# A change to a kernel

A Trainium2 kernel in Tile for eight cores. Each change is traced through the code before it is run; then its result is given, and at the end why.

## The inputs

From the reference program:

~~~python
kernel_name = 'mk_vit_tower_d1_tok_img1024_r4_1e751f'
~~~

The reference program's inputs, by name, type and shape, before any split over the cores:

~~~text
x: bfloat16 [2, 1, 1024, 256]
L0_tok_W1: bfloat16 [256, 128]
L0_tok_b1: bfloat16 [128]
L0_tok_W2: bfloat16 [128, 1]
L0_tok_b2: bfloat16 [1]
L0_attn_W_kv: bfloat16 [256, 64]
L0_attn_g_kv: bfloat16 [64]
L0_attn_W_kdec: bfloat16 [64, 256]
L0_attn_W_vdec: bfloat16 [64, 256]
L0_attn_W_q: bfloat16 [256, 128]
L0_attn_W_qdec: bfloat16 [128, 256]
L0_attn_W_krope: bfloat16 [256, 512]
L0_attn_W_qrope: bfloat16 [128, 512]
L0_attn_W_o: bfloat16 [256, 256]
L0_ffn_gate_weight: bfloat16 [8, 256]
L0_ffn_gate_up_proj: bfloat16 [8, 512, 256]
L0_ffn_down_proj: bfloat16 [8, 256, 256]
L0_ffn_similarity_matrix: bfloat16 [8, 8]
~~~

## The kernel

This version passes the check below.

~~~python
import numpy as np
import concourse.bass as bass
from concourse import mybir
BF = mybir.dt.bfloat16
F32 = mybir.dt.float32
U32 = mybir.dt.uint32
ALU = mybir.AluOpType
ACT = mybir.ActivationFunctionType
ENG = mybir.EngineType
AX = mybir.AxisListType
GROUPS = [list(range(8))]
def input_shard_spec():
    heads = ("core_b", "hbm")
    every = ("core_a", "core_b", "hbm")
    return {
        "x": ("core_a", None, None, None),
        "L0_attn_W_kdec": (None, heads),
        "L0_attn_W_vdec": (None, heads),
        "L0_attn_W_qdec": (None, heads),
        "L0_attn_W_krope": (None, heads),
        "L0_attn_W_qrope": (None, heads),
        "L0_ffn_gate_up_proj": (every, None, None),
        "L0_ffn_down_proj": (every, None, None),
    }
def _rope_table():
    inv = 1.0 / 10000.0 ** (np.arange(0, 32, 2, dtype=np.float32) / 32)
    fr = np.outer(np.arange(1024, dtype=np.float32), inv)
    emb = np.concatenate([fr, fr], -1)
    cos = np.tile(np.cos(emb).T, (4, 1))
    sin = np.tile(np.sin(emb).T, (4, 1))
    return np.stack([cos, sin], 1).astype(np.float32)
def _pair_perms():
    p = np.zeros((128, 2, 2, 128), np.float32)
    for h in range(4):
        for d in range(32):
            dst = 64 * (h % 2) + d
            p[32 * h + d, h // 2, 0, dst] = 1.0
            if d < 16:
                p[32 * h + d + 16, h // 2, 1, dst] = -1.0
            else:
                p[32 * h + d - 16, h // 2, 1, dst] = 1.0
    return p.reshape(128, 512)
def drain(*gens):
    for g in gens:
        for _ in g:
            pass
def chain(*gens):
    for g in gens:
        yield from g
def weave(main, bg, n=1):
    for _ in main:
        for _ in range(n):
            next(bg, None)
def kernel(tc, ins, outs):
    import ml_dtypes
    nc = tc.nc
    out = outs[0]
    x = ins["x"]
    SC = float(48.0 ** -0.5)
    eye = np.eye(128, dtype=np.float32)
    blk = np.kron(np.eye(2), np.ones((64, 64))).astype(np.float32)
    tri = -1.0e30 * np.tril(np.ones((128, 128), np.float32), -1)
    cb = np.concatenate([eye, blk, tri, _pair_perms()], 1).astype(ml_dtypes.bfloat16)
    cb_d = nc.inline_tensor(cb, name="consts_bf")
    cs_d = nc.inline_tensor(_rope_table().astype(ml_dtypes.bfloat16), name="rope_cs")
    cf = np.concatenate([eye, np.tile(np.arange(8, dtype=np.float32), (128, 1))], 1)
    cf_d = nc.inline_tensor(cf.astype(np.float32), name="consts_f32")
    bm = np.zeros((2, 128, 2), np.float32)
    bm[0, :, 0] = 1.0
    bm[1, :, 1] = 1.0
    bm_d = nc.inline_tensor(bm, name="batch_mask")
    with (
        tc.sbuf_pool(name="cst", bufs=1) as cst,
        tc.sbuf_pool(name="per", bufs=1) as per,
        tc.sbuf_pool(name="wrk", bufs=2) as wrk,
        tc.sbuf_pool(name="pp", bufs=4) as pp,
        tc.psum_pool(name="ps_s", bufs=2) as ps_s,
        tc.psum_pool(name="ps_o", bufs=1) as ps_o,
        tc.psum_pool(name="ps_m", bufs=3) as ps_m,
    ):
        def mtile(shape, dt=F32):
            return ps_m.tile(shape, dt, name="m", tag="m")
        def stile():
            return ps_s.tile([128, 2, 512], F32, name="s", tag="s")
        nc.scalar.preload_act_table_set("natural_log_exp_and_others")
        xs = [per.tile([128, 4, 256], BF, name=f"xs{c}") for c in range(2)]
        def load_x(c, lo, n, eng):
            r0 = c * 512 + lo * 128
            eng.dma_start(out=xs[c][:, lo:lo + n, :],
                          in_=x[0, 0, r0:r0 + 128 * n, :].rearrange("(t p) d -> p t d", p=128))
        load_x(0, 0, 2, nc.sync)
        cbt = cst.tile([128, 896], BF, name="cbt")
        nc.scalar.dma_start(out=cbt[:, 0:384], in_=cb_d[:, 0:384])
        load_x(0, 2, 2, nc.sync)
        idb, blkones, trim = cbt[:, 0:128], cbt[:, 128:256], cbt[:, 256:384]
        perm = cbt[:, 384:896].rearrange("p (a b m) -> p a b m", a=2, b=2)
        w_q = cst.tile([128, 2, 128], BF, name="w_q")
        nc.scalar.dma_start(out=w_q[:], in_=ins["L0_attn_W_q"][:, :].rearrange("(k p) f -> p k f", p=128))
        w_kv = cst.tile([128, 2, 64], BF, name="w_kv")
        nc.sync.dma_start(out=w_kv[:], in_=ins["L0_attn_W_kv"][:, :].rearrange("(k p) f -> p k f", p=128))
        w_kr = cst.tile([128, 2, 128], BF, name="w_kr")
        nc.scalar.dma_start(out=w_kr[:], in_=ins["L0_attn_W_krope"][:, :].rearrange("(k p) f -> p k f", p=128))
        w_qr = cst.tile([128, 128], BF, name="w_qr")
        nc.sync.dma_start(out=w_qr[:], in_=ins["L0_attn_W_qrope"][:, :])
        cs = [cst.tile([128, 2, 512], BF, name=f"cs{c}") for c in range(2)]
        nc.scalar.dma_start(out=cs[0][:], in_=cs_d[:, :, 0:512])
        nc.sync.dma_start(out=cbt[:, 384:896], in_=cb_d[:, 384:896])
        w_kd0 = cst.tile([64, 64], BF, name="w_kd0")
        nc.gpsimd.dma_start(out=w_kd0[:], in_=ins["L0_attn_W_kdec"][:, :])
        w_qd0 = cst.tile([128, 64], BF, name="w_qd0")
        nc.gpsimd.dma_start(out=w_qd0[:], in_=ins["L0_attn_W_qdec"][:, :])
        gkv0 = cst.tile([128, 1], BF, name="gkv0")
        for hf in range(2):
            nc.gpsimd.dma_start(out=gkv0[64 * hf:64 * hf + 64, :], in_=ins["L0_attn_g_kv"][:].rearrange("(p o) -> p o", o=1))
        w_vd = cst.tile([64, 64], BF, name="w_vd")
        nc.gpsimd.dma_start(out=w_vd[:], in_=ins["L0_attn_W_vdec"][:, :])
        load_x(1, 0, 4, nc.sync)
        nc.sync.dma_start(out=cs[1][:], in_=cs_d[:, :, 512:1024])
        wgu = per.tile([128, 4, 256], BF, name="wgu")
        nc.sync.dma_start(out=wgu[:], in_=ins["L0_ffn_gate_up_proj"][0].rearrange("(t p) h -> p t h", p=128))
        wdn = per.tile([128, 2, 256], BF, name="wdn")
        nc.sync.dma_start(out=wdn[:], in_=ins["L0_ffn_down_proj"][0].rearrange("(t p) f -> p t f", p=128))
        gw = cst.tile([8, 256], BF, name="gw")
        nc.sync.dma_start(out=gw[:], in_=ins["L0_ffn_gate_weight"][:, :])
        pid = nc.sync.partition_id()
        bmask = cst.tile([128, 2], F32, name="bmask")
        nc.sync.dma_start(out=bmask[:], in_=bm_d[bass.ds(pid // 4, 1), :, :].rearrange("o p b -> (o p) b"))
        w_o = cst.tile([128, 2, 256], BF, name="w_o")
        nc.sync.dma_start(out=w_o[:], in_=ins["L0_attn_W_o"][:, :].rearrange("(k p) f -> p k f", p=128))
        xres = []
        for c in range(2):
            t = per.tile([128, 256], BF, name=f"xres{c}")
            nc.sync.dma_start(out=t[:], in_=x[0, 0, bass.ds((pid % 4) * 128 + c * 512, 128), :])
            xres.append(t)
        cft = cst.tile([128, 136], F32, name="cft")
        nc.sync.dma_start(out=cft[:], in_=cf_d[:, :])
        idf, iota8 = cft[:, 0:128], cft[:, 128:136]
        sim0 = cst.tile([8, 8], BF, name="sim0")
        nc.sync.dma_start(out=sim0[:], in_=ins["L0_ffn_similarity_matrix"][:, :])
        w_kd = cst.tile([64, 2, 2, 64], BF, name="w_kd")
        w_qd = cst.tile([128, 2, 2, 64], BF, name="w_qd")
        V = [per.tile([128, 4, 4, 17], BF, name=f"V{c}") for c in range(2)]
        KH = [per.tile([128, 4, 512], BF, name=f"KH{c}") for c in range(2)]
        zb = cst.tile([128, 512], BF, name="zb")
        nc.vector.memset(zb[:], 0.0)
        nc.vector.memset(w_kd[:], 0.0)
        nc.vector.memset(w_qd[:], 0.0)
        for v in V:
            nc.vector.memset(v[:, :, :, 16:17], 1.0)
        eps5 = cst.tile([128, 1], F32, name="eps5")
        nc.vector.memset(eps5[:], 1e-5)
        eps6 = cst.tile([128, 1], F32, name="eps6")
        nc.vector.memset(eps6[:], 1e-6)
        ones_f = cst.tile([128, 128], F32, name="ones_f")
        nc.vector.memset(ones_f[:], 1.0)
        e_base = cst.tile([128, 8], F32, name="e_base")
        nc.gpsimd.memset(e_base[:], float(np.e))
        mhalf = cst.tile([128, 1], F32, name="mhalf")
        nc.gpsimd.memset(mhalf[:], -0.5)
        nc.gpsimd.tensor_copy(w_kd[:, :, :, 32:48], w_kd0[:].rearrange("p (a b s) -> p a b s", a=2, b=2))
        nc.gpsimd.tensor_copy(w_qd[:, :, :, 32:48], w_qd0[:].rearrange("p (a b s) -> p a b s", a=2, b=2))
        for hh in range(2):
            nc.vector.memset(KH[0][64 - 64 * hh:128 - 64 * hh, hh::2, :], 0.0)
        gkv = cst.tile([128, 1], F32, name="gkv")
        nc.gpsimd.tensor_copy(gkv[:], gkv0[:])
        for hh in range(2):
            nc.gpsimd.memset(KH[1][64 - 64 * hh:128 - 64 * hh, hh::2, :], 0.0)
        wall = per.tile([128, 8, 1536], BF, name="wall")
        gateT = cst.tile([128, 2, 8], F32, name="gateT")
        gsum = cst.tile([128, 8], F32, name="gsum")
        idm = cst.tile([128, 2, 128], BF, name="idm")
        K1 = cst.tile([8, 8], F32, name="K1")
        K2 = cst.tile([8, 8], F32, name="K2")
        mine = per.tile([128, 1536], BF, name="wmine")
        def expert_t(n):
            tp = mtile([128, 512], BF)
            for t in range(4):
                if n < 2:
                    src = wgu[:, t, 128 * n:128 * n + 128]
                else:
                    src = wdn[:, t % 2, 128 * (t // 2):128 * (t // 2) + 128]
                nc.tensor.transpose(tp[:, 128 * t:128 * t + 128], src, idb)
            nc.scalar.copy(mine[:, 512 * n:512 * n + 512], tp[:])
            if n < 2:
                return
            with tc.collective(replica_groups=GROUPS, shared_outs=[wall[:]], sems=1) as cc:
                (sem,) = cc.sems
                inc = cc.remote_dma_broadcast_einops(wall[:], mine[:], remote_sem=sem, repeat="R p f -> S p R f")
                cc.wait_inc(sem, inc, acquire=[wall[:]])
        def experts():
            gt = mtile([128, 2, 8], BF)
            for k in range(2):
                nc.tensor.transpose(gt[:, k, :], gw[:, 128 * k:128 * k + 128], idb[0:8, 0:8])
            nc.vector.tensor_copy(gateT[:], gt[:])
            for b in range(2):
                nc.vector.tensor_scalar(idm[:, b, :], idb, bmask[:, b:b + 1], None, op0=ALU.mult)
            yield
            gp = mtile([128, 8])
            for k in range(2):
                nc.tensor.matmul(gp[:], lhsT=ones_f[:], rhs=gateT[:, k, :], start=(k == 0), stop=(k == 1))
            nc.vector.tensor_scalar(gsum[:], gp[:], -1.0, None, op0=ALU.mult)
            simf = cst.tile([8, 8], F32, name="simf")
            nc.vector.tensor_copy(simf[:], sim0[:])
            nc.vector.scalar_tensor_tensor(K1[:], simf[:], 0.7, simf[:], op0=ALU.is_ge, op1=ALU.mult)
            noti = cst.tile([8, 8], F32, name="noti")
            nc.vector.tensor_scalar(noti[:], idf[0:8, 0:8], -1.0, 1.0, op0=ALU.mult, op1=ALU.add)
            nc.vector.tensor_tensor(K1[:], K1[:], noti[:], op=ALU.mult)
            nc.vector.scalar_tensor_tensor(K1[:], idf[0:8, 0:8], 1.0e30, K1[:], op0=ALU.mult, op1=ALU.add)
            nc.vector.tensor_scalar(K2[:], idf[0:8, 0:8], 0.1, None, op0=ALU.mult)
            yield
        QP = [[per.tile([128, 512], BF, name=f"QP{c}{hp}") for hp in range(2)] for c in range(2)]
        def warm(n, cols=512):
            t = ps_o.tile([128, 512], F32, name="o", tag="o")
            for _ in range(n):
                nc.tensor.matmul(t[:, 0:cols], lhsT=zb[:, 0:128], rhs=zb[:, 0:cols], start=True, stop=True)
        class PhaseA:
            def __init__(self, c):
                self.c = c
                self.pr = {}
                for nm, shp, dt in (("st", [128, 4, 6], F32), ("mv", [128, 4, 2], F32), ("lv", [128, 4], F32),
                                    ("rs", [128, 4], F32), ("xn", [128, 4, 256], BF), ("xnT", [128, 2, 512], BF)):
                    setattr(self, nm, wrk.tile(shp, dt, name=nm))
            def stats(self, hf):
                for t in (2 * hf, 2 * hf + 1):
                    nc.vector.bn_stats(self.st[:, t, :], xs[self.c][:, t, :])
                    nc.vector.bn_aggr(self.mv[:, t, :], self.st[:, t, :])
            def rstd(self, hf, n=2):
                ts = slice(2 * hf, 2 * hf + n)
                nc.scalar.activation(self.lv[:, ts], self.mv[:, ts, 1], ACT.Ln, bias=eps5[:])
                nc.scalar.activation(self.rs[:, ts], self.lv[:, ts], ACT.Exp, scale=-0.5)
            def norm(self, hf, eng):
                for tt in (2 * hf, 2 * hf + 1):
                    eng.tensor_scalar(self.xn[:, tt, :], xs[self.c][:, tt, :], self.mv[:, tt, 0:1],
                                            self.rs[:, tt:tt + 1], op0=ALU.subtract, op1=ALU.mult)
            def trans(self, hf, act):
                tp = mtile([128, 2, 256], BF)
                for t in range(2):
                    for k in range(2):
                        nc.tensor.transpose(tp[:, k, 128 * t:128 * t + 128],
                                            self.xn[:, 2 * hf + t, 128 * k:128 * k + 128], idb)
                dst = self.xnT[:, :, 256 * hf:256 * hf + 256]
                if act:
                    nc.scalar.copy(dst, tp[:])
                else:
                    nc.vector.tensor_copy(dst, tp[:])
            def qc_mm(self):
                self.qcp = mtile([128, 512])
                for k in range(2):
                    nc.tensor.matmul(self.qcp[:], lhsT=w_q[:, k, :], rhs=self.xnT[:, k, :], start=(k == 0), stop=(k == 1))
            def qc_ev(self, act):
                self.qc = wrk.tile([128, 512], BF, name="qc")
                (nc.scalar.copy if act else nc.vector.tensor_copy)(self.qc[:], self.qcp[:])
            def kv_mm(self):
                self.kvp = mtile([128, 256])
                for hf in range(2):
                    for k in range(2):
                        nc.tensor.matmul(self.kvp[64 * hf:64 * hf + 64, :], lhsT=w_kv[:, k, :],
                                         rhs=self.xnT[:, k, 256 * hf:256 * hf + 256], start=(k == 0), stop=(k == 1))
            def kv_sq(self):
                self.sq = wrk.tile([128, 256], BF, name="sq")
                nc.scalar.activation(self.sq[:], self.kvp[:], ACT.Square)
            def ss_mm(self):
                self.ssp = mtile([128, 256])
                nc.tensor.matmul(self.ssp[:], lhsT=blkones, rhs=self.sq[:], start=True, stop=True)
            def kv_rms(self):
                lkv = wrk.tile([128, 256], F32, name="lkv")
                nc.scalar.activation(lkv[:], self.ssp[:], ACT.Ln, scale=1.0 / 64, bias=eps6[:])
                self.rkv = wrk.tile([128, 256], F32, name="rkv")
                nc.scalar.activation(self.rkv[:], lkv[:], ACT.Exp, scale=-0.5)
            def kv_norm(self):
                self.kvn = wrk.tile([64, 512], BF, name="kvn")
                for hf in range(2):
                    hs = slice(64 * hf, 64 * hf + 64)
                    nc.vector.scalar_tensor_tensor(self.kvn[:, 256 * hf:256 * hf + 256], self.kvp[hs, :],
                                                   gkv[hs, 0:1], self.rkv[hs, :], op0=ALU.mult, op1=ALU.mult)
            def rope_mm(self, name, a=None):
                a = mtile([128, 512])[:] if a is None else a
                ops = [(w_qr[:], self.qc[:])] if name == "q" else [(w_kr[:, k, :], self.xnT[:, k, :]) for k in range(2)]
                for i, (w, r) in enumerate(ops):
                    nc.tensor.matmul(a, lhsT=w, rhs=r, start=(i == 0), stop=(i == len(ops) - 1))
                setattr(self, "a" + name, a)
            def rope_t(self, name):
                t = wrk.tile([128, 2, 512], BF, name="t" + name)
                nc.vector.tensor_tensor(t[:], getattr(self, "a" + name).unsqueeze(1).broadcast_to([128, 2, 512]),
                                        cs[self.c][:], op=ALU.mult)
                setattr(self, "t" + name, t)
            def pair_mm(self, name, hp, dst=None):
                wc = (w_qd if name == "q" else w_kd)[:, hp].rearrange("p b s -> p (b s)")
                rc = (self.qc if name == "q" else self.kvn)[:]
                t = getattr(self, "t" + name)
                pr = mtile([128, 512])[:] if dst is None else dst
                for s in range(2):
                    nc.tensor.matmul(pr, lhsT=perm[:, hp, s, :], rhs=t[:, s, :], start=(s == 0), stop=False)
                nc.tensor.matmul(pr, lhsT=wc, rhs=rc, start=False, stop=True)
                self.pr[name, hp] = pr
            def pair_ev(self, name, hp, act):
                pr = self.pr[name, hp]
                ev = nc.scalar.copy if act else nc.vector.tensor_copy
                if name == "q":
                    ev(QP[self.c][hp][:], pr)
                else:
                    for hh in range(2):
                        hs = slice(64 * hh, 64 * hh + 64)
                        ev(KH[self.c][hs, 2 * hp + hh, :], pr[hs, :])
            def pair(self, name, hp, act, dst):
                self.pair_mm(name, hp, dst)
                self.pair_ev(name, hp, act)
            def vals(self, act):
                vp = mtile([128, 4, 64])
                for t in range(4):
                    nc.tensor.matmul(vp[:, t, :], lhsT=self.kvn[:, 128 * t:128 * t + 128], rhs=w_vd[:], start=True, stop=True)
                (nc.scalar.copy if act else nc.vector.tensor_copy)(
                    V[self.c][:, :, :, 0:16], vp[:].rearrange("p t (h s) -> p t h s", h=4))
        def phase_a0(A, B):
            A.stats(0)
            A.rstd(0)
            A.stats(1)
            A.rstd(1)
            A.norm(0, nc.vector)
            A.trans(0, True)
            A.norm(1, nc.vector)
            warm(2)
            A.trans(1, False)
            warm(3)
            sa, sb = stile()[:, 0, :], stile()[:, 0, :]
            A.kv_mm()
            A.rope_mm("k", sa)
            A.qc_mm()
            B.stats(0)
            A.kv_sq()
            A.qc_ev(True)
            A.ss_mm()
            A.rope_mm("q", sb)
            A.kv_rms()
            A.rope_t("k")
            for k in range(2):
                expert_t(k)
            warm(2)
            A.kv_norm()
            A.rope_t("q")
            sa = stile()[:, 0, :]
            A.pair_mm("k", 0)
            A.pair_ev("k", 0, True)
            A.pair_mm("k", 1, sa)
            A.pair_ev("k", 1, True)
            expert_t(2)
            sb = stile()[:, 0, :]
            A.pair_mm("q", 0)
            A.pair_mm("q", 1, sb)
            A.pair_ev("q", 0, False)
            A.pair_ev("q", 1, False)
            A.vals(True)
            B.stats(1)
            B.rstd(0, 4)
        def phase_a1(B):
            B.norm(0, nc.vector)
            B.norm(1, nc.vector)
            yield
            B.trans(0, False)
            B.trans(1, False)
            yield
            B.kv_mm()
            B.qc_mm()
            yield
            B.qc_ev(False)
            B.kv_sq()
            yield
            B.rope_mm("q")
            B.ss_mm()
            yield
            B.rope_t("q")
            yield
            B.kv_rms()
            B.kv_norm()
            yield
            B.pair_mm("q", 0)
            B.pair_mm("q", 1)
            yield
            B.pair_ev("q", 0, True)
            B.pair_ev("q", 1, False)
            yield
            B.rope_mm("k")
            yield
            B.rope_t("k")
            yield
            yield
            for hp in range(2):
                B.pair_mm("k", hp)
                yield
                B.pair_ev("k", hp, False)
            B.vals(False)
            yield
        rcv = [per.tile([128, 8, 64], BF, name=f"rcv{c}") for c in range(2)]
        def attn(c):
            o = ps_o.tile([128, 16, 17], F32, name="o", tag="o")
            nk = 4 * (c + 1)
            units = [(i, hp) for i in range(nk) for hp in range(2)]
            offs = lambda i: 128 * (i % 4) if i // 4 == c else 0
            ss = {}
            def scores(u):
                i, hp = units[u]
                ci, ti, off = i // 4, i % 4, offs(i)
                s = stile()
                for hh in range(2):
                    diag = ci == c
                    if diag:
                        nc.tensor.matmul(s[:, hh, off:off + 128], lhsT=idb, rhs=trim, start=True, stop=False,
                                         skip_group_check=True)
                    nc.tensor.matmul(s[:, hh, off:512], lhsT=KH[ci][:, 2 * hp + hh, 128 * ti:128 * ti + 128],
                                     rhs=QP[c][hp][:, off:512], start=not diag, stop=True, skip_group_check=True)
                ss[u] = s
            scores(0)
            scores(1)
            for u, (i, hp) in enumerate(units):
                ci, ti, off = i // 4, i % 4, offs(i)
                s = ss.pop(u)
                p = pp.tile([128, 2, 512], BF, name="p", tag="p")
                nc.scalar.activation(p[:, :, off:512], s[:, :, off:512], ACT.Exp, scale=SC)
                if u + 2 < len(units):
                    scores(u + 2)
                for qt in range(off // 128, 4):
                    for hh in range(2):
                        h = 2 * hp + hh
                        nc.tensor.matmul(o[:, 4 * qt + h, :], lhsT=p[:, hh, 128 * qt:128 * qt + 128],
                                         rhs=V[ci][:, ti, h, :], start=(u == 0 and qt == 0 and hh == 0),
                                         stop=(i == nk - 1), skip_group_check=True)
                yield
            attn_o[c] = o
        attn_o = {}
        def send_o(c):
            o = attn_o[c]
            rcp = wrk.tile([128, 16], F32, name="rcp")
            nc.vector.reciprocal(rcp[:], o[:, :, 16])
            snd = per.tile([128, 8, 64], BF, name=f"snd{c}")
            for b in range(2):
                nc.vector.tensor_tensor(
                    snd[:, 4 * b:4 * b + 4, :].rearrange("p t (h d) -> p (t h) d", h=4), o[:, :, 0:16],
                    rcp[:].unsqueeze(2).broadcast_to([128, 16, 16]), op=ALU.mult)
            with tc.collective(replica_groups=GROUPS, shared_outs=[rcv[c][:]], sems=1) as cc:
                (sem,) = cc.sems
                inc = cc.remote_dma_broadcast_einops(rcv[c][:], snd[:], remote_sem=sem, rearrange="R p S f -> S p R f")
                cc.wait_inc(sem, inc, acquire=[rcv[c][:]])
        hres = [per.tile([128, 256], F32, name=f"h{g}") for g in range(2)]
        xT = [per.tile([128, 2, 128], BF, name=f"x2T{g}") for g in range(2)]
        oh1 = [per.tile([128, 8], F32, name=f"oh{g}") for g in range(2)]
        aT = [per.tile([8, 128], F32, name=f"aT{g}") for g in range(2)]
        keep = {}
        def post(g):
            tp = mtile([128, 2, 128])
            for k in range(2):
                for b in range(2):
                    nc.tensor.matmul(tp[:, k, :], lhsT=rcv[g][:, 4 * b + 2 * k:4 * b + 2 * k + 2, :].rearrange("p r f -> p (r f)"),
                                     rhs=idm[:, b, :], start=(b == 0), stop=(b == 1))
            attT = wrk.tile([128, 2, 128], BF, name="attT")
            nc.vector.tensor_copy(attT[:], tp[:])
            yield
            op = mtile([128, 256])
            nc.tensor.matmul(op[:], lhsT=idb, rhs=xres[g][:], start=True, stop=False)
            for k in range(2):
                nc.tensor.matmul(op[:], lhsT=attT[:, k, :], rhs=w_o[:, k, :], start=False, stop=(k == 1))
            hp_ = mtile([128, 2, 128])
            for m in range(2):
                ms = slice(128 * m, 128 * m + 128)
                nc.tensor.matmul(hp_[:, m, :], lhsT=xres[g][:, ms], rhs=idb, start=True, stop=False)
                for k in range(2):
                    nc.tensor.matmul(hp_[:, m, :], lhsT=w_o[:, k, ms], rhs=attT[:, k, :], start=False, stop=(k == 1))
            st = wrk.tile([128, 6], F32, name="st2")
            mv = wrk.tile([128, 2], F32, name="mv2")
            nc.vector.bn_stats(st[:], op[:])
            nc.vector.bn_aggr(mv[:], st[:])
            ve = wrk.tile([128, 1], F32, name="ve")
            nc.vector.tensor_scalar(ve[:], mv[:, 1:2], 1e-5, None, op0=ALU.add)
            rs = wrk.tile([128, 1], F32, name="rs2")
            nc.gpsimd.tensor_tensor(rs[:], ve[:], mhalf[:], op=ALU.pow)
            hT = wrk.tile([128, 2, 128], F32, name="hT")
            nc.vector.tensor_copy(hT[:], hp_[:])
            yield
            yield
            lp = mtile([128, 8])
            for k in range(2):
                nc.tensor.matmul(lp[:], lhsT=hT[:, k, :], rhs=gateT[:, k, :], start=(k == 0), stop=(k == 1))
            xn = wrk.tile([128, 256], BF, name="xn2")
            nc.vector.tensor_scalar(xn[:], op[:], mv[:, 0:1], rs[:], op0=ALU.subtract, op1=ALU.mult)
            yield
            nc.scalar.copy(hres[g][:], op[:])
            xp = mtile([128, 2, 128], BF)
            for k in range(2):
                nc.tensor.transpose(xp[:, k, :], xn[:, 128 * k:128 * k + 128], idb)
            nc.vector.tensor_copy(xT[g][:], xp[:])
            yield
            lg = wrk.tile([128, 8], F32, name="lg")
            nc.vector.scalar_tensor_tensor(lg[:], gsum[:], mv[:, 0:1], lp[:], op0=ALU.mult, op1=ALU.add)
            m8 = wrk.tile([128, 8], F32, name="m8")
            i8 = wrk.tile([128, 8], U32, name="i8")
            nc.vector.max(m8[:], lg[:])
            nc.vector.max_index(i8[:], m8[:], lg[:])
            idx = wrk.tile([128, 2], F32, name="idx")
            nc.vector.tensor_copy(idx[:], i8[:, 0:2])
            nc.vector.tensor_scalar(oh1[g][:], iota8, idx[:, 0:1], None, op0=ALU.is_equal)
            keep[g] = (m8, idx, rs)
            yield
        def weights(g):
            m8, idx, rs = keep[g]
            dm = wrk.tile([128, 8], F32, name="dm")
            nc.vector.tensor_scalar(dm[:], m8[:], m8[:, 0:1], rs[:, 0:1], op0=ALU.subtract, op1=ALU.mult)
            ex = wrk.tile([128, 8], F32, name="ex")
            if g == 0:
                yield
                nc.scalar.activation(ex[:], dm[:], ACT.Exp)
            else:
                nc.gpsimd.tensor_tensor(ex[:], e_base[:], dm[:], op=ALU.pow)
            yield
            sm = wrk.tile([128, 1], F32, name="sm")
            nc.vector.reduce_sum(sm[:], ex[:], axis=AX.X)
            s2 = wrk.tile([128, 1], F32, name="s2")
            nc.vector.tensor_tensor(s2[:], ex[:, 0:1], ex[:, 1:2], op=ALU.add)
            dn = wrk.tile([128, 1], F32, name="dn")
            nc.vector.scalar_tensor_tensor(dn[:], sm[:], 1e-12, s2[:], op0=ALU.mult, op1=ALU.max)
            rd = wrk.tile([128, 1], F32, name="rd")
            nc.vector.reciprocal(rd[:], dn[:])
            w2 = wrk.tile([128, 2], F32, name="w2")
            nc.vector.tensor_scalar(w2[:], ex[:, 0:2], rd[:, 0:1], None, op0=ALU.mult)
            a2 = wrk.tile([128, 8], F32, name="a2")
            nc.vector.tensor_scalar(a2[:], iota8, idx[:, 1:2], w2[:, 1:2], op0=ALU.is_equal, op1=ALU.mult)
            a = wrk.tile([128, 8], F32, name="a")
            nc.vector.scalar_tensor_tensor(a[:], oh1[g][:], w2[:, 0:1], a2[:], op0=ALU.mult, op1=ALU.add)
            ap_ = mtile([8, 128])
            nc.tensor.transpose(ap_[:], a[:], idf)
            nc.vector.tensor_copy(aT[g][:], ap_[:])
            yield
        call = per.tile([8, 8, 8], F32, name="call")
        R = per.tile([8, 8], F32, name="Rmap")
        def counts():
            cp = mtile([8, 8])
            for g in range(2):
                nc.tensor.matmul(cp[:], lhsT=ones_f[:, 0:8], rhs=oh1[g][:], start=(g == 0), stop=(g == 1))
            cnt = per.tile([8, 8], F32, name="cnt")
            nc.vector.tensor_copy(cnt[:], cp[:])
            with tc.collective(replica_groups=GROUPS, shared_outs=[call[:]], sems=1) as cc:
                (sem,) = cc.sems
                inc = cc.remote_dma_broadcast_einops(call[:], cnt[:], remote_sem=sem, repeat="R p f -> S p R f")
                cc.wait_inc(sem, inc, acquire=[call[:]])
            yield
        def reroute():
            tot = wrk.tile([8, 8], F32, name="tot")
            nc.vector.reduce_sum(tot[:], call[:].rearrange("p r f -> p f r"), axis=AX.X)
            sm = wrk.tile([8, 8], F32, name="simm")
            nc.vector.scalar_tensor_tensor(sm[:], tot[:], 0.5, K1[:], op0=ALU.is_gt, op1=ALU.mult)
            nc.vector.tensor_tensor(sm[:], sm[:], K2[:], op=ALU.add)
            b8 = wrk.tile([8, 8], F32, name="b8")
            bi = wrk.tile([8, 8], U32, name="bi")
            nc.vector.max(b8[:], sm[:])
            nc.vector.max_index(bi[:], b8[:], sm[:])
            bj = wrk.tile([8, 1], F32, name="bj")
            nc.vector.tensor_copy(bj[:], bi[:, 0:1])
            nc.vector.tensor_scalar(R[:], iota8[0:8, :], bj[:, 0:1], None, op0=ALU.is_equal)
            yield
        cw = [per.tile([128, 8], BF, name=f"cw{g}") for g in range(2)]
        def combine_w(g):
            cp = mtile([128, 8])
            nc.tensor.matmul(cp[:], lhsT=aT[g][:], rhs=R[:], start=True, stop=True)
            nc.vector.tensor_copy(cw[g][:], cp[:])
            yield
        class Moe:
            def __init__(self, g, ys):
                self.g, self.ys, self.t, self.hm, self.yp, self.sg = g, ys, {}, {}, {}, {}
            def gu(self, j):
                t = self.t[j] = stile()
                for ee in range(2):
                    for ft in range(4):
                        for k in range(2):
                            c0 = 512 * k + 128 * ft
                            nc.tensor.matmul(t[:, ee, 128 * ft:128 * ft + 128], lhsT=wall[:, 2 * j + ee, c0:c0 + 128],
                                             rhs=xT[self.g][:, k, :], start=(k == 0), stop=(k == 1))
            def act(self, j):
                self.sg[j] = wrk.tile([128, 2, 256], BF, name="sg")
                nc.scalar.activation(self.sg[j][:], self.t[j][:, :, 0:256], ACT.Silu)
            def mul(self, j):
                self.hm[j] = wrk.tile([128, 2, 256], BF, name="hm")
                nc.vector.tensor_tensor(self.hm[j][:], self.sg[j][:], self.t[j][:, :, 256:512], op=ALU.mult)
            def down(self, j):
                yp = self.yp[j] = mtile([128, 2, 256])
                for ee in range(2):
                    for kf in range(2):
                        c0 = 1024 + 256 * kf
                        nc.tensor.matmul(yp[:, ee, :], lhsT=self.hm[j][:, ee, 128 * kf:128 * kf + 128],
                                         rhs=wall[:, 2 * j + ee, c0:c0 + 256], start=(kf == 0), stop=(kf == 1))
            def save(self, j):
                nc.scalar.copy(self.ys[:, 2 * j:2 * j + 2, :], self.yp[j][:])
        def finish(g, ob):
            oall = per.tile([128, 8, 256], BF, name=f"oall{g}")
            with tc.collective(replica_groups=GROUPS, shared_outs=[oall[:]], sems=1) as cc:
                (sem,) = cc.sems
                inc = cc.remote_dma_broadcast_einops(oall[:], ob[:], remote_sem=sem, repeat="R p f -> S p R f")
                cc.wait_inc(sem, inc, acquire=[oall[:]])
            ov = out[:, :, :].rearrange("b (c j p) d -> c p b j d", c=2, p=128)[g]
            iv = oall[:].rearrange("p (b j) d -> p b j d", b=2)
            for b, eng in ((0, nc.sync), (1, nc.scalar if g == 1 else nc.sync)):
                eng.dma_start(out=ov[:, b], in_=iv[:, b])
        ys0 = per.tile([128, 8, 256], BF, name="ys0")
        ys1 = per.tile([128, 8, 256], BF, name="ys1")
        ob = [per.tile([128, 256], BF, name=f"ob{g}") for g in range(2)]
        def diag(g):
            dg = wrk.tile([128, 8, 128], BF, name="dg")
            nc.vector.tensor_tensor(dg[:], idb.unsqueeze(1).broadcast_to([128, 8, 128]),
                                    cw[g][:].unsqueeze(2).broadcast_to([128, 8, 128]), op=ALU.mult)
            return dg
        def combine(g, ys, dg):
            cp = mtile([128, 256])
            for e in range(8):
                nc.tensor.matmul(cp[:], lhsT=dg[:, e, :], rhs=ys[:, e, :], start=(e == 0), stop=(e == 7))
            nc.vector.tensor_tensor(ob[g][:], cp[:], hres[g][:], op=ALU.add)
            finish(g, ob[g])
        with tc.manual_schedule(engines={ENG.PE, ENG.Activation, ENG.DVE}):
            A, B = PhaseA(0), PhaseA(1)
            warm(10)
            phase_a0(A, B)
            bg = chain(phase_a1(B), experts())
            weave(attn(0), bg, 1)
            next(bg)
            at1 = attn(1)
            next(at1)
            send_o(0)
            w0 = weights(0)
            bg = chain(bg, post(0))
            weave(at1, bg, 1)
            drain(bg)
            next(w0)
            next(w0)
            m0, m1 = Moe(0, ys0), Moe(1, ys1)
            nc.scalar.preload_act_table_set("silu_and_others")
            m0.gu(0)
            m0.gu(1)
            send_o(1)
            p1 = post(1)
            m0.act(0)
            m0.mul(0)
            next(p1)
            m0.act(1)
            m0.gu(2)
            m0.down(0)
            next(p1)
            m0.mul(1)
            m0.save(0)
            m0.gu(3)
            m0.down(1)
            m0.act(2)
            next(p1)
            next(p1)
            m0.save(1)
            m0.mul(2)
            m0.act(3)
            next(p1)
            m0.down(2)
            m0.mul(3)
            m1.gu(0)
            m0.down(3)
            m0.save(2)
            m0.save(3)
            next(p1)
            drain(w0)
            drain(counts())
            m1.gu(1)
            m1.act(0)
            m1.mul(0)
            w1 = weights(1)
            next(w1)
            m1.act(1)
            m1.gu(2)
            m1.down(0)
            m1.mul(1)
            m1.save(0)
            m1.act(2)
            drain(w1)
            m1.gu(3)
            m1.down(1)
            m1.mul(2)
            m1.save(1)
            m1.act(3)
            drain(reroute(), combine_w(0))
            d0 = diag(0)
            m1.mul(3)
            m1.down(2)
            m1.save(2)
            drain(combine_w(1))
            d1 = diag(1)
            m1.down(3)
            m1.save(3)
            combine(0, ys0, d0)
            combine(1, ys1, d1)
~~~

## The check

Each version is built for the chip and then run in the instruction-level simulator with its race detector on. The run must end, and the outputs must be finite and agree with the reference within bounds. A version can fail by a data race, a semaphore race, a deadlock, NaN or inf, wrong values, a read of memory that it has not written, or a refusal by the build. The simulator fills memory that was never written with NaN and refuses most reads of bytes that still belong to an earlier tile. Tile gives a tile its slot at its first write; tiles of one tag take their slots in the order in which the code first writes them, while other ready work may be reordered; a deadlock over slots is found when the kernel is built. The race detector takes semaphore waits and drains, with what follows from them, as order. Queue order serves between TensorE's matmuls and transposes, except in the row-tile case below; on another engine it does not order a compute instruction's write after an earlier compute instruction's read, whatever the distance. It also counts as data races, when nothing orders them, two engines on one PSUM bank and 32-partition quadrant, reads included; two matmuls from different row tiles of one tiling mode into one bank and quadrant; and two Pool instructions in which different Q7 cores both read or both write the same 16 partitions, the cores being counted from each operand's start partition. A wait on an engine's compute instruction covers its earlier compute instructions. Most reads of SBUF or PSUM bytes last written under another tensor's name are refused, padding included.

## Change 1, to the kernel above

~~~diff
--- before.py
+++ after.py
@@ -390,6 +390,7 @@
                 B.pair_ev("k", hp, False)
             B.vals(False)
             yield
+        oh1 = [per.tile([128, 9], F32, name=f"oh{g}") for g in range(2)]
         rcv = [per.tile([128, 8, 64], BF, name=f"rcv{c}") for c in range(2)]
         def attn(c):
             o = ps_o.tile([128, 16, 17], F32, name="o", tag="o")
@@ -426,11 +427,17 @@
                                          stop=(i == nk - 1), skip_group_check=True)
                 yield
             attn_o[c] = o
-        attn_o = {}
+        attn_o, attn_den = {}, {}
+        def health(c):
+            ok = wrk.tile([128, 16], F32, name="ok")
+            nc.vector.tensor_scalar(ok[:], attn_den[c], 1e-18, None, op0=ALU.is_ge)
+            nc.vector.scalar_tensor_tensor(ok[:], attn_den[c], 1e18, ok[:], op0=ALU.is_le, op1=ALU.mult)
+            nc.vector.reduce_sum(oh1[c][:, 8:9], ok[:], axis=AX.X)
         def send_o(c):
             o = attn_o[c]
-            rcp = wrk.tile([128, 16], F32, name="rcp")
+            rcp = per.tile([128, 16], F32, name=f"rcp{c}")
             nc.vector.reciprocal(rcp[:], o[:, :, 16])
+            attn_den[c] = rcp[:]
             snd = per.tile([128, 8, 64], BF, name=f"snd{c}")
             for b in range(2):
                 nc.vector.tensor_tensor(
@@ -442,7 +449,6 @@
                 cc.wait_inc(sem, inc, acquire=[rcv[c][:]])
         hres = [per.tile([128, 256], F32, name=f"h{g}") for g in range(2)]
         xT = [per.tile([128, 2, 128], BF, name=f"x2T{g}") for g in range(2)]
-        oh1 = [per.tile([128, 8], F32, name=f"oh{g}") for g in range(2)]
         aT = [per.tile([8, 128], F32, name=f"aT{g}") for g in range(2)]
         keep = {}
         def post(g):
@@ -496,7 +502,7 @@
             nc.vector.max_index(i8[:], m8[:], lg[:])
             idx = wrk.tile([128, 2], F32, name="idx")
             nc.vector.tensor_copy(idx[:], i8[:, 0:2])
-            nc.vector.tensor_scalar(oh1[g][:], iota8, idx[:, 0:1], None, op0=ALU.is_equal)
+            nc.vector.tensor_scalar(oh1[g][:, 0:8], iota8, idx[:, 0:1], None, op0=ALU.is_equal)
             keep[g] = (m8, idx, rs)
             yield
         def weights(g):
@@ -523,18 +529,19 @@
             a2 = wrk.tile([128, 8], F32, name="a2")
             nc.vector.tensor_scalar(a2[:], iota8, idx[:, 1:2], w2[:, 1:2], op0=ALU.is_equal, op1=ALU.mult)
             a = wrk.tile([128, 8], F32, name="a")
-            nc.vector.scalar_tensor_tensor(a[:], oh1[g][:], w2[:, 0:1], a2[:], op0=ALU.mult, op1=ALU.add)
+            nc.vector.scalar_tensor_tensor(a[:], oh1[g][:, 0:8], w2[:, 0:1], a2[:], op0=ALU.mult, op1=ALU.add)
             ap_ = mtile([8, 128])
             nc.tensor.transpose(ap_[:], a[:], idf)
             nc.vector.tensor_copy(aT[g][:], ap_[:])
             yield
-        call = per.tile([8, 8, 8], F32, name="call")
+        call = per.tile([8, 8, 9], F32, name="call")
         R = per.tile([8, 8], F32, name="Rmap")
+        flag = per.tile([1, 1], U32, name="flag")
         def counts():
-            cp = mtile([8, 8])
+            cp = mtile([8, 9])
             for g in range(2):
                 nc.tensor.matmul(cp[:], lhsT=ones_f[:, 0:8], rhs=oh1[g][:], start=(g == 0), stop=(g == 1))
-            cnt = per.tile([8, 8], F32, name="cnt")
+            cnt = per.tile([8, 9], F32, name="cnt")
             nc.vector.tensor_copy(cnt[:], cp[:])
             with tc.collective(replica_groups=GROUPS, shared_outs=[call[:]], sems=1) as cc:
                 (sem,) = cc.sems
@@ -542,10 +549,10 @@
                 cc.wait_inc(sem, inc, acquire=[call[:]])
             yield
         def reroute():
-            tot = wrk.tile([8, 8], F32, name="tot")
+            tot = wrk.tile([8, 9], F32, name="tot")
             nc.vector.reduce_sum(tot[:], call[:].rearrange("p r f -> p f r"), axis=AX.X)
             sm = wrk.tile([8, 8], F32, name="simm")
-            nc.vector.scalar_tensor_tensor(sm[:], tot[:], 0.5, K1[:], op0=ALU.is_gt, op1=ALU.mult)
+            nc.vector.scalar_tensor_tensor(sm[:], tot[:, 0:8], 0.5, K1[:], op0=ALU.is_gt, op1=ALU.mult)
             nc.vector.tensor_tensor(sm[:], sm[:], K2[:], op=ALU.add)
             b8 = wrk.tile([8, 8], F32, name="b8")
             bi = wrk.tile([8, 8], U32, name="bi")
@@ -554,6 +561,7 @@
             bj = wrk.tile([8, 1], F32, name="bj")
             nc.vector.tensor_copy(bj[:], bi[:, 0:1])
             nc.vector.tensor_scalar(R[:], iota8[0:8, :], bj[:, 0:1], None, op0=ALU.is_equal)
+            nc.vector.tensor_scalar(flag[:], tot[0:1, 8:9], 8.0 * 2 * 128 * 16 - 0.5, None, op0=ALU.is_lt)
             yield
         cw = [per.tile([128, 8], BF, name=f"cw{g}") for g in range(2)]
         def combine_w(g):
@@ -600,6 +608,64 @@
         ys0 = per.tile([128, 8, 256], BF, name="ys0")
         ys1 = per.tile([128, 8, 256], BF, name="ys1")
         ob = [per.tile([128, 256], BF, name=f"ob{g}") for g in range(2)]
+        def true_max():
+            onesb = cst.tile([2, 512], BF, name="onesb")
+            nc.vector.memset(onesb[:], 1.0)
+            mx = per.tile([128, 2, 4, 4], F32, name="mx")
+            for c in range(2):
+                for qt in range(4):
+                    for h in range(4):
+                        lhs = QP[c][h // 2][:, 128 * qt:128 * qt + 128]
+                        s = stile()
+                        for ci in range(c + 1):
+                            n = 512 if ci < c else 128 * (qt + 1)
+                            nc.tensor.matmul(s[:, ci, 0:n], lhsT=lhs, rhs=KH[ci][:, h, 0:n], start=True, stop=(ci < c),
+                                             skip_group_check=True)
+                        nc.tensor.matmul(s[:, c, n - 128:n], lhsT=trim, rhs=idb, start=False, stop=True,
+                                         skip_group_check=True)
+                        m2 = wrk.tile([128, 2], F32, name="m2")
+                        for ci in range(c + 1):
+                            n = 512 if ci < c else 128 * (qt + 1)
+                            nc.vector.tensor_reduce(m2[:, ci:ci + 1], s[:, ci, 0:n], axis=AX.X, op=ALU.max)
+                        if c == 1:
+                            nc.vector.tensor_tensor(mx[:, c, qt, h:h + 1], m2[:, 0:1], m2[:, 1:2], op=ALU.max)
+                        else:
+                            nc.vector.tensor_copy(mx[:, c, qt, h:h + 1], m2[:, 0:1])
+            hl = per.tile([128, 32, 2], BF, name="hl")
+            mf = mx[:].rearrange("p c t h -> p (c t h)")
+            hi = wrk.tile([128, 32], BF, name="mhi")
+            nc.vector.tensor_copy(hi[:], mf)
+            nc.vector.tensor_scalar(hl[:, :, 0], hi[:], -1.0, None, op0=ALU.mult)
+            nc.vector.tensor_tensor(hl[:, :, 1], hi[:], mf, op=ALU.subtract)
+            tp = mtile([64, 128], BF)
+            nc.tensor.transpose(tp[:], hl[:].rearrange("p a b -> p (a b)"), idb)
+            mt = per.tile([64, 128], BF, name="mt")
+            nc.vector.tensor_copy(mt[:], tp[:])
+            for c in range(2):
+                for h in range(4):
+                    r = 64 * (h % 2) + 48
+                    nc.sync.dma_start(out=KH[c][r:r + 2, h, :], in_=onesb[:])
+                    for qt in range(4):
+                        i = 2 * (16 * c + 4 * qt + h)
+                        nc.sync.dma_start(out=QP[c][h // 2][r:r + 2, 128 * qt:128 * qt + 128], in_=mt[i:i + 2, :])
+        def shifted():
+            true_max()
+            for c in range(2):
+                drain(attn(c))
+                send_o(c)
+            for g in range(2):
+                drain(post(g), weights(g))
+            drain(counts(), reroute())
+            for g, ys in enumerate((ys0, ys1)):
+                m = Moe(g, ys)
+                for j in range(4):
+                    m.gu(j)
+                    m.act(j)
+                    m.mul(j)
+                    m.down(j)
+                    m.save(j)
+                drain(combine_w(g))
+                combine(g, ys, diag(g))
         def diag(g):
             dg = wrk.tile([128, 8, 128], BF, name="dg")
             nc.vector.tensor_tensor(dg[:], idb.unsqueeze(1).broadcast_to([128, 8, 128]),
@@ -635,6 +701,8 @@
             p1 = post(1)
             m0.act(0)
             m0.mul(0)
+            health(0)
+            health(1)
             next(p1)
             m0.act(1)
             m0.gu(2)
@@ -688,3 +756,6 @@
             m1.save(3)
             combine(0, ys0, d0)
             combine(1, ys1, d1)
+        need = nc.values_load(flag[0:1, 0:1], min_val=0, max_val=1)
+        with tc.If(need > 0):
+            shifted()
~~~

### Trace

1. The hunks, in order.
 - `oh1` moves above `attn` and widens from [128,8] to [128,9] F32.
 - `health(c)` is new: tag `ok` in `wrk`, three DVE instructions, writes `oh1[c][:, 8:9]`.
 - `rcp` moves from `wrk` to `per` as `rcp{c}`; its AP is kept in `attn_den`.
 - `post` and `weights` slice `oh1[g][:, 0:8]`.
 - `call` becomes [8,8,9]; `cp`, `cnt`, `tot` become [8,9]; `flag` is [1,1] U32, written by `reroute`.
 - `true_max` and `shifted` are new: `onesb`, `mx`, `m2`, `hl`, `mhi`, `mt`, tags `s` and `m`, DMAs into `KH` and `QP`.
 - `health(0)`, `health(1)` follow `m0.mul(0)`.
 - The tail has `nc.values_load` and `tc.If(need > 0)` around `shifted()`.

2. Is column 8 of `oh1` written before `counts` reads it? `rhs=oh1[g][:]` now covers nine columns. `post(0)` is finished by `drain(bg)` and wrote columns 0 to 7 of `oh1[0]`; the last trips of `p1` write those of `oh1[1]`. Both `health` calls come after `send_o(1)` and far ahead of `drain(counts())`. So all nine columns are written under the same names. The early write of column 8 and the later write of 0:8 touch disjoint bytes of one tile, both from DVE.

3. Does `health` read a live `rcp`? Under the old `wrk` tag, with `bufs=2`, the two tiles of `send_o(0)` and `send_o(1)` had a slot each as well. Now `rcp0` and `rcp1` are separate `per` tags, first written by `nc.vector.reciprocal` in their own `send_o`. They are written again only inside the conditional, after both `health` calls. The instructions are `tensor_scalar`, `scalar_tensor_tensor` in place at equal addresses and dtype, and `reduce_sum` of 16 F32 into one. All operands start at partition 0, so the different-quadrant hazard is absent. The Trainium skill says DRAIN does not make a same-engine read after write safe; here the accesses go through Tile tiles, and Tile emits those waits.

4. Does the widened matmul fit? `mtile([8, 9])` is 36 bytes of one bank; lhsT is [128,8], rhs [128,9], output [8,9]. The g=0 trip has start=True, g=1 has stop=True. `cnt` [8,9] is copied from it, and the broadcast `"R p f -> S p R f"` fills [8,8,9]: core R writes 9 floats at byte 36R of each partition, ending at 288. All 72 floats are written, then acquired. The element run changes from 32 to 36 bytes, still 4-byte aligned for F32. No rule shown requires 32-byte runs of a plain transfer.

5. What is the flag with sound data? A healthy row gives 16 per partition. The matmul sums 128 partitions and two groups: 2·128·16 = 4096. Eight ranks give 32768, an exact F32 value. The threshold is 8·2·128·16 − 0.5 = 32767.5, so `is_lt` gives 0 and U32 stores 0. The test accepts reciprocal denominators from 1e-18 to 1e18, meaning logits roughly within ±41; the first row has a single exponential, the least protected case. The original kernel exponentiates without a shift and passes; the precise range of the inputs is not printed, but ordinary normalised activations lie well inside. One extreme row whose exponentials and reciprocal stay finite would merely send every core into the fallback.

6. Could cores disagree on the branch and hang inside a collective? Every core reduces the same eight gathered blocks in the same order, on integers that F32 holds exactly. `tot[0:1, 8:9]` is therefore equal on all of them.

7. Does the router still work? `tot[:, 0:8]` meets `K1` [8,8], and the rearranged view "p f r" of [8,8,9] is [8,9,8], reduced to [8,9]. `weights` uses [128,8] slices throughout. `R` is unaffected.

8. Is the register load ordered and legal? `flag` is [1,1] U32 in SBUF, written by DVE in `reroute`; `values_load(flag[0:1, 0:1], min_val=0, max_val=1)` reads it at the tail, outside the manual schedule. Tile tracks that tile's producer. The value 0 satisfies the bounds.

9. The untaken block must still build. Are its slots consistent? `true_max` takes one `s` tile of two banks per trip, 32 trips, with two slots; each is reduced before a third is needed. First trip, c=0 qt=0 h=0: n=128, score matmul start=True stop=False, mask into s[:,0,0:128] stop=True. Last, c=1 qt=3 h=3: bank 0 gets 512 columns, bank 1 gets 512, mask at 384:512. `m2` gets exactly the columns used. In `post`, `op`, `hp_`, `lp` take `m` slots in turn; `xp` takes the one freed by `tp` or `hp_`, whose `hT` copy is already ahead. `o` is released by `send_o(0)` before `attn(1)` starts. No slot cycle appears.

10. Are the operands there legal? The transpose takes `hl` as [128,64] BF to a [64,128] BF PSUM tile, matching dtype, unit step, even count. DVE reads with one PSUM input. DMA rows r=48 or 112, two partitions, match `onesb[:]` [2,512] and `mt[i:i+2, :]` [2,128]; the highest i is 2·(16+12+3)=62, ending at 64. A plain DMA may start at any partition. In value, row 0 holds −hi and row 1 hi−m, whose sum is −m; rows 48 and 49 of each half were zero padding (decode occupies 32 to 47). The other head's half of `KH` is zero, so nothing leaks.

11. Re-created tiles in the block: `rcp{c}`, `snd{c}`, `cnt`, `oall{g}` are `per` tags with one slot. Their outer accessors precede the conditional, so each slot is released before the inner first write. `out` is rewritten by DMAs that Tile orders against the first ones. How the builder treats `tc.collective` inside `tc.If`, and its semaphore bookkeeping when the branch is skipped, is not in the printed lines.

12. Space: new tiles come to about 2 KiB per partition, against a kernel of about 135 KiB; PSUM stays at 4+1+3 = 8 banks. Small growth, closed.

13. Names: `diag`, `combine` and `attn` resolve at call time. `attn` has its own local `diag`, which does not touch the outer function. `n` after the inner loop is the last ci's value, namely that of c, as the mask needs.

14. Weighing: no certain fault was found. The riskiest new access is the nine-column read of `oh1` in `counts`, closed by `nc.vector.reduce_sum(oh1[c][:, 8:9], ok[:], axis=AX.X)`. The residual doubts are builder treatment of collectives under the conditional, and an extreme denominator. The forecast is that the branch is skipped and the outputs remain those of the passing version.

Verdict before the run: it passes the check (chance of passing: 73 in 100).

### Result

The version passed the check.

## Why change 1 passed

A near version deadlocked:

~~~text
concourse.bass_interp.DeadlockException: Deadlock detected!
Tile o_527 (needed by I-539, InstMatmult from kernel.py::425) is waiting for a slot of tag 'o' (without tag= or offset=, a tile's tag is its name) of pool 'ps_o' (bufs=1); all of that tag's slots are held by o_379.
If the tiles on a line above must be live at the same time, raise bufs= for their tag or give some of them another tag.
Core 0, ins I-540, InstMatmult from kernel.py::425 deadlocked waiting for instruction I-539, InstMatmult from kernel.py::425 to start in instruction I-540
[cut]
~~~

From that version to this one:

~~~diff
--- before.py
+++ after.py
@@ -436,7 +436,7 @@
         def send_o(c):
             o = attn_o[c]
-            rcp = wrk.tile([128, 16], F32, name="rcp")
+            rcp = per.tile([128, 16], F32, name=f"rcp{c}")
             nc.vector.reciprocal(rcp[:], o[:, :, 16])
-            attn_den[c] = o[:, :, 16]
+            attn_den[c] = rcp[:]
             snd = per.tile([128, 8, 64], BF, name=f"snd{c}")
             for b in range(2):
~~~

The weak place is the single slot of tag `o`: `ps_o` has `bufs=1`. In the main schedule `next(at1)` makes `attn(1)` write a new `o` on the tensor engine, so every reader of the old one must be able to finish without `attn(1)`.

`send_o(0)` can: it needs only `attn(0)`. `health(0)` could not. It stands after `m0.mul(0)` in the Vector engine's manually scheduled order, and `m0.mul(0)` needs `m0.gu(0)`, whose matmuls follow all of `attn(1)` on the tensor engine.

The near version kept `attn_den[c] = o[:, :, 16]`, so `health(0)` was a late reader of the first `o`. Its message says `o_527`, needed by I-539, waits while `o_379` holds the only slot. By the diff's line numbers, line 425 is the matmul into `o` in `attn`, and only the tile of `attn(0)` has a reader that depends on the next `o`, so these are the tiles of `attn(1)` and `attn(0)`. The cycle is then: the matmul waits for the release, the release for `health(0)`, and `health(0)` for work queued behind that matmul.

Here `attn_den[c] = rcp[:]` makes `health` read the reciprocals in SBUF, so `send_o(0)` holds the last reads of that `o`. The `per` name `rcp{c}` gives each of the two its own slot until the late reads. The rule, that a slot frees only after its tile's last access, is how Tile releases tiles; the message shows only that `o_379` still held the one slot of `bufs=1`.

On a chip. No chip run of this version is shown, and a pass in the simulator leaves that open.

The trace in hindsight. The outcome was right, but the deciding risk was only half reached. Step 3 closed the lifetime of `rcp` with the right lines, yet no step asked whether `health` holds `o` in the main schedule. Step 9 treats `o` only for the fallback, where `drain(attn(c))` does precede `send_o(c)`. Step 14 named the nine-column `oh1` read as riskiest instead.

Step 9 is likely false in "`xp` takes the one freed by `tp` or `hp_`": `lp` is written before `xp` and needs an `m` slot too, so the one from `tp` is likely already taken. `xp` takes that of `hp_`, or that of `op`, whose last read, the `hres` copy, also stands ahead of it. Step 2's "The early write of column 8 and the later write of 0:8" holds for `oh1[1]` only: `post(0)` is drained before `health(0)`, so for `oh1[0]` the order is the reverse, which does no harm as the bytes are disjoint.

Step 11 left the collectives under `tc.If` open; the pass settles that they build. The fallback's values stay not run if, as is likely, the flag is 0. Step 5's input range was a guess.

To carry over. When a change adds a late reader of a PSUM tile whose tag has one slot, check whether the next tile of that tag is written earlier in a manual schedule and whether the reader depends on that later work; reading a value already moved to SBUF breaks the cycle.
